# A change to a kernel

A Trainium2 kernel in raw Bass. Each change is traced through the code before it is run; then its result is given, and at the end why.

## The inputs

The reference program's inputs, by name, type and shape:

~~~text
x: float32 [64, 128, 256]
ctx_1024: float32 [64, 128, 256]
L0_xattn_W_q: float32 [256, 256]
L0_xattn_b_q: float32 [256]
L0_xattn_W_k: float32 [256, 256]
L0_xattn_b_k: float32 [256]
L0_xattn_W_v: float32 [256, 256]
L0_xattn_b_v: float32 [256]
L0_xattn_W_out: float32 [256, 256]
L0_xattn_b_out: float32 [256]
L0_ffn_W1: float32 [8, 256, 1024]
L0_ffn_b1: float32 [8, 1024]
L0_ffn_W2: float32 [8, 512, 256]
L0_ffn_b2: float32 [8, 256]
L0_ffn_Wr: float32 [256, 8]
L0_ffn_br: float32 [8]
~~~

## The kernel

This version passes the check below. Parts that the changes do not touch are left out, as marked.

~~~python
import math
from contextlib import ExitStack
import concourse.bass as bass
from concourse import mybir
F32 = mybir.dt.float32
F32R = mybir.dt.float32r
BF16 = mybir.dt.bfloat16
I32 = mybir.dt.int32
U32 = mybir.dt.uint32
ALU = mybir.AluOpType
ACT = mybir.ActivationFunctionType
AX_X = mybir.AxisListType.X
P = 128
D = 256
KC = D // P
H = 16
DH = D // H
E = 8
TOPK = 2
F = 512
FC = F // P
EPS = 1e-5
SCALE = DH ** -0.5
GB = 4
LB = 8
HC = 4
NCH = H // HC
ROW = 272
TOK, GATE = D, D + 1
EB = 2 * P
ET = EB // P
C_ID, C_TRI, C_ONE, C_I8, C_BASE, C_THR, C_BLK, C_T8, C_P, C_PAR, C_END = 0, 128, 256, 384, 392, 400, 464, 608, 672, 673, 675
C_BQ, C_BK, C_BV, C_WR, C_ALL = 675, 677, 679, 681, 700
DT = 32
LG, RK, CN = D, D + 32, D + 96
M = 12
def sizes(NB):
    T = NB * P
    REG = T + EB
    NBLK = (T * TOPK + E * (EB - 1)) // EB
    return T, REG, NBLK
def moe_layer(nc, x, ctxT, wqT, wkT, wvT, woT, bo, w1, b1, w2, b2, br, cst, out):
    NB = x.shape[0]
    T, REG, NT = sizes(NB)
    NI = NB // LB
    U = 4
    NTURN = -(-NT // U)
    NTH = T // EB
    HM = FC // 2
    EARLY = NB * 3 // 4
    assert NB % LB == 0 and NI >= 3 and M % U == 0 and EARLY % GB == 0
    assert (EARLY * P * TOPK - E * (EB - 1)) // EB >= M
    xs = nc.dram_tensor("routed_rows", (E * REG + EB, ROW), F32, kind="Internal").ap()
    def real(t):
        return 0 <= t < NB
    def count(t, per=1, done=None):
        return t * per + (per if done is None else done)
    def groups(t, per=1):
        return (t // GB + 1) * per
    def pairs(t, per=1):
        return (t // 2 + 1) * per
    def blk(i, u):
        return i * U + u
    def has(i, u):
        return not isinstance(i, int) or 0 <= i * U + u < NT
    def upto(i, u, per=1, done=None):
        return i * (U * per) + (u * per + (per if done is None else done))
    def upto2(i, u):
        return i * (U // 2 * 16) + (u // 2 + 1) * 16
    def turns(eng, slot, begun):
        for b in range(begun, M):
            slot(b // U, b % U)
        with eng.Fori(M // U, NTURN - 1) as i:
            for u in range(U):
                slot(i, u)
        for u in range(NT - U * (NTURN - 1)):
            slot(NTURN - 1, u)
    with ExitStack() as ctx:
        def sem(name):
            return ctx.enter_context(nc.semaphore(name))
        def sb(name, shape, dt):
            return ctx.enter_context(nc.sbuf_tensor(name, shape, dt))
        def overlaid(name, first, second):
            pair, need = [], 0
            for tiles in (first, second):
                with ExitStack() as part:
                    pair.append([part.enter_context(nc.sbuf_tensor(*tile)) for tile in tiles])
                need = max(need, sum(math.prod(shape[1:]) for _, shape, _ in tiles))
            sb(name, [P, need], F32)
            return pair
        bank = [ctx.enter_context(nc.psum_tensor(f"bank{i}", [P, 512], F32)) for i in range(8)]
        (w_in, x_in, c_in, xn, t_hi, t_lo, w_hi3, w_lo3), (w2l, w2h, xh, xl, yg) = overlaid(
            "inputs_then_w2",
            [("w_in", [P, 4, KC, D], F32), ("x_in", [P, LB, D], F32), ("ctx_T", [P, 2, KC, GB * P], F32), ("xn", [P, LB, D], F32),
# ... lines 95 to 189 left out
        b1r = sb("b1_rows", [E * 2 * FC, P], F32)
        b1T = sb("b1_columns", [P, E * 2 * FC], F32)
        b1c = sb("block_b1", [P, 2, 2 * FC], F32)
        b2r = sb("b2_rows", [P, E * D], F32)
        scratch = sb("table_scratch", [P, (E + 2) * NT], F32)
        cnt = sb("counts", [P, E], F32)
        nbk = sb("blocks_of", [P, E], F32)
        incl = sb("blocks_upto", [P, E], F32)
        flat = scratch[0:1, :]
        full = sb("full_blocks_of", [P, E], F32)
        part = sb("early_blocks_of", [P, E + 1], F32)
        skip = sb("rows_skipped", [P, E], F32)
        from0 = sb("early_rows_of_first", [P, 1], F32)
        pad_t = sb("idle_rows", [P, ET, ROW], F32)
        pad = pad_t[:]
        tab = sb("tables", [1, 2, NT], I32)
        prow = sb("idle_at", [1, E], I32)
        prf = sb("idle_at_f", [1, E], F32)
        w1r0 = sb("w1_raw0", [P, KC, 2 * F], F32)
        w1h0 = sb("w1_hi0", [P, KC, 2 * F], F32R)
        w1l0 = sb("w1_lo0", [P, KC, 2 * F], F32R)
        w1r, w1h, w1l = (w1r0, w1r1), (w1h0, w1h1), (w1l0, w1l1)
        xb = sb("block_rows", [P, 2, ET, ROW], F32)
        tk = sb("block_tokens", [P, U, ET], I32)
        gt = sb("block_gates", [P, U, ET], F32)
        s_cnt = sem("counts_summed"); s_cr = sem("counts_read"); s_padz = sem("idle_zeroed"); s_dum = sem("spare_rows_stored"); s_t = sem("table_step"); s_tab = sem("tables_done")
        s_b2 = sem("b2_rows_loaded"); s_bg = sem("block_b2_gated")
        s_b1l = sem("b1_rows_loaded"); s_b1t = sem("b1_transposed"); s_b1 = sem("b1_columns_copied")
        s_w2 = [sem(f"w2_expert{e}_loaded") for e in range(E)]; s_w2h = sem("w2_hi_done"); s_w2l = sem("w2_lo_done"); s_w2lp = sem("w2_lo_by_pool")
        s_pad = sem("idle_rows_ready"); s_pd = sem("idle_rows_stored")
        s_ld = [sem(f"block_loaded{k}") for k in range(2)]
        s_w1 = [sem(f"block_w1_loaded{k}") for k in range(2)]; s_w1h = sem("block_w1_hi"); s_w1l = sem("block_w1_lo")
        s_meta = sem("block_meta_read"); s_bT = sem("block_T_done"); s_bh = sem("block_hi_done"); s_bl = sem("block_lo_done")
        s_a = sem("up_a_done"); s_g = sem("up_g_done"); s_sa = sem("silu_done"); s_ac = sem("act_done")
        s_ah = sem("act_hi_done"); s_al = sem("act_lo_done"); s_y = sem("down_done"); s_yg = sem("y_gated_done")
        s_add = sem("rows_added"); s_turn = sem("add_turns")
        block = ctx.enter_context(nc.Block())
        @block.sync
        def _(sp):
            def load_x(t):
                if real(t - LB):
                    sp.wait_ge(s_xn, count(t - LB))
                sp.dma_start(x_in[:, t % LB, :], x[t]).then_inc(s_ldx[t % LB], 16)
            def load_c(g):
                if g >= 2:
                    sp.wait_ge(s_clo, KC * (g - 1))
                sp.dma_start(c_in[:, g % 2], ctxT[g]).then_inc(s_ldc[g % 2], 16)
            def before():
                for t in range(4):
                    load_x(t)
                sp.dma_start(consts[:], cst).then_inc(s_const, 16)
# ... lines 241 to 249 left out
            def slot(t):
                if real(t - 3):
                    sp.wait_ge(s_x2, count(t - 3))
                    sp.dma_start(out[(t - 3) * P:(t - 2) * P, :], x2[:, (t - 3) % 2, :]).then_inc(s_x2d[(t - 3) % 2], 16)
                if real(t - 1):
                    if real(t - 3):
                        sp.wait_ge(s_xb, count(t - 3))
                    sp.dma_start(xres[:, (t - 1) % 2, :], x[t - 1]).then_inc(s_ldr[(t - 1) % 2], 16)
                if real(t + 14):
                    load_x(t + 14)
                if t % GB == 0 and real(t + 3 * GB):
                    load_c(t // GB + 3)
                if real(t):
                    sp.wait_ge(s_mT, count(t))
                    for part in range(2):
                        sp.dma_start(nmr[part:part + 97:32, t % 2, :],
                                     nmT[H * part:H * (part + 1), t % 2, :]).then_inc(s_mrow[t % 2], 16)
            def load_rows(i, u):
                r = sp.value_load(tab[0:1, 1, bass.ds(blk(i, u), 1)], min_val=0, max_val=E * REG)
                if has(i, u - 2):
                    sp.wait_ge(s_bT, upto(i, u - 2))
                    sp.wait_ge(s_meta, upto(i, u - 2))
                sp.dma_start(xb[:, u % 2], xs[bass.ds(r, EB), :].rearrange("(t p) c -> p t c", p=P)).then_inc(s_ld[u % 2], 16)
            def load_w1(i, u):
                e = sp.value_load(tab[0:1, 0, bass.ds(blk(i, u), 1)], min_val=0, max_val=E - 1)
                if has(i, u - 2):
                    sp.wait_ge(s_w1h, upto(i, u - 2, KC))
                    sp.wait_ge(s_w1l, upto(i, u - 2, KC))
                sp.dma_start(w1r[u % 2][:], w1.rearrange("e k n -> (e k) n")[bass.ds(e * D, D), :]
                             .rearrange("(c p) n -> p c n", p=P)).then_inc(s_w1[u % 2], 16)
            def expert_slot(i, u):
                if has(i, u + 2):
                    if isinstance(i, int) and blk(i, u + 2) == M:
                        sp.wait_ge(s_tab, 2)
                        sp.wait_ge(s_sc, 16 * TOPK * NB)
                        sp.wait_ge(s_pd, 16 * E)
                    load_rows(i, u + 2)
                    load_w1(i, u + 2)
            def prepare(t):
# ... lines 289 to 295 left out
                if t == 62:
                    sp.wait_ge(s_tab, 1)
                    sp.wait_ge(s_free, EARLY)
                    load_w1(0, 0)
# ... lines 300 to 313 left out
        def _(pe):
            mm = nc.tensor.matmul
            def split3(dst, a_hi, a_lo, b_hi, b_lo):
                n = len(a_hi)
                for c in range(n):
                    mm(dst, a_hi[c], b_hi[c], start=(c == 0), stop=False)
                    mm(dst, a_hi[c], b_lo[c], start=False, stop=False)
                    last = mm(dst, a_lo[c], b_hi[c], start=False, stop=(c == n - 1))
                return last
            def to_T(t, bk):
                pe.wait_ge(s_xn, count(t))
                for c in range(KC):
                    last = nc.tensor.transpose(bk[:, c * P:(c + 1) * P], xn[:, t % LB, c * P:(c + 1) * P], ident)
                last.then_inc(s_xT, 1)
            def qk_proj(g, o, bk):
                par = g % 2
                if o == 0:
                    pe.wait_ge(s_xl, GB * (g + 1))
                if o == 2:
                    pe.wait_ge(s_clo, KC * (g + 1))
                w, c0, src = (0 if o < 2 else 1), (o % 2) * P, (0 if o < 2 else KC)
                split3(bk[:, :],
                       [w_hi[w][:, c, c0:c0 + P] for c in range(KC)], [w_lo[w][:, c, c0:c0 + P] for c in range(KC)],
                       [t_hi[:, par, src + c, :] for c in range(KC)], [t_lo[:, par, src + c, :] for c in range(KC)]
                       ).then_inc(s_qk, 1)
            def v_proj(t, bk):
                q, par = t % GB, (t // GB) % 2
                pe.wait_ge(s_clo, KC * (t // GB + 1))
                sl = slice(q * P, (q + 1) * P)
                split3(bk[:, 0:D],
                       [t_hi[:, par, KC + c, sl] for c in range(KC)], [t_lo[:, par, KC + c, sl] for c in range(KC)],
                       [w_hi[2][:, c, :] for c in range(KC)], [w_lo[2][:, c, :] for c in range(KC)]
                       ).then_inc(s_vm, 1)
# ... lines 347 to 448 left out
            def slot(t):
                q, g = t % GB, t // GB + 1
                if real(t):
                    scores(t)
                if t == 0:
                    to_T(LB, bank[6])
                    pe.wait_ge(s_bvr, 1)
                    for c in range(KC):
                        last = mm(bank[4][:, 0:D], ct[:, c].rearrange("p t m -> p (t m)"), w_in[:, 3, c, :],
                                  start=(c == 0), stop=(c == KC - 1))
                    last.then_inc(s_bvo, 1)
                    pe.wait_ge(s_set, 1)
                    pe.wait_ge(s_ones, 1)
                if real(GB * g):
                    if real(t - 1):
                        pe.wait_ge(s_mT, count(t - 1))
                    qk_proj(g, q, bank[5])
                squares_and_out(t)
                ranks_and_logits(t)
                if real(t - 1):
                    scores_T(t - 1)
                if real(t + 4):
                    if real(t - 3):
                        pe.wait_ge(s_x2, count(t - 3))
                    else:
                        pe.wait_ge(s_v, t + 4)
                    v_proj(t + 4, bank[7])
                if real(t):
                    pe.wait_ge(s_nm, count(t))
                    pe.wait_ge(s_ev, min(GB + t + 1, NB))
                    nc.tensor.transpose(bank[5][0:2 * H, 0:P // 2].bitcast(BF16),
                                        nm[:].rearrange("p t h -> p (t h)"), id_bf[:]).then_inc(s_mt, 1)
                if real(t - 1):
                    pv(t - 1, 0)
                    pv(t - 1, 1)
                if real(t + 9):
                    pe.wait_ge(s_xl, t + 9)
                    to_T(t + 9, bank[6])
                if real(t - 1):
                    pv(t - 1, 2)
                    pv(t - 1, 3)
            def rows_T(i, u):
                pe.wait_ge(s_ld[u % 2], upto2(i, u))
                if has(i, u - 1):
                    pe.wait_ge(s_bl, upto(i, u - 1))
                for c in range(KC):
                    for t in range(ET):
                        last = nc.tensor.transpose(bank[5][:, c * EB + t * P:c * EB + (t + 1) * P],
                                                   xb[:, u % 2, t, c * P:(c + 1) * P], ident)
                last.then_inc(s_bT, 1)
            def up(i, u, bk, half, side):
                k = u % 2
                for m in range(HM):
                    at = side * F + (HM * half + m) * P
                    dst = bk[:, m * EB:(m + 1) * EB]
                    for c in range(KC):
                        mm(dst, w1h[k][:, c, at:at + P], xh[:, k, c, :], start=(c == 0), stop=False)
                        mm(dst, w1h[k][:, c, at:at + P], xl[:, k, c, :], start=False, stop=False)
                        last = mm(dst, w1l[k][:, c, at:at + P], xh[:, k, c, :], start=False, stop=(c == KC - 1))
                return last
            def down(i, u, e):
                pe.wait_ge(s_al, upto(i, u, 2))
                for t in range(ET):
                    if has(i, u - 1):
                        pe.wait_ge(s_yg, upto(i, u - 1, ET, t + 1))
                    dst = bank[6 + t][:, 0:D]
                    for c in range(FC):
# ... lines 516 to 521 left out
            def expert(i, u):
                return pe.value_load(tab[0:1, 0, bass.ds(blk(i, u), 1)], min_val=0, max_val=E - 1)
            def up_half(i, u, half):
                if half == 0:
                    pe.wait_ge(s_bl, upto(i, u))
                    pe.wait_ge(s_w1l, upto(i, u, KC))
                if has(i, u - 1):
                    pe.wait_ge(s_sa, upto(i, u - 1, FC, HM * (half + 1)))
                up(i, u, bank[2 * half], half, 0).then_inc(s_a, 1)
                if has(i, u - 1):
                    pe.wait_ge(s_ac, upto(i, u - 1, FC, HM * (half + 1)))
                up(i, u, bank[2 * half + 1], half, 1).then_inc(s_g, 1)
            def expert_slot(i, u, between=None):
                up_half(i, u, 0)
                if has(i, u + 1):
                    rows_T(i, u + 1)
                if between is not None:
                    ranks_and_logits(between)
                up_half(i, u, 1)
                if has(i, u - 1):
                    if isinstance(i, int) and blk(i, u) == 1:
                        pe.wait_ge(s_w2l, E // 2)
                        pe.wait_ge(s_w2lp, E)
                        pe.wait_ge(s_x2, NB)
                    down(i, u - 1, expert(i, u - 1))
            def last(i, u):
                down(i, u - 1, expert(i, u - 1))
# ... lines 549 to 564 left out
        def _(act):
            def xT_hi(t, bk):
                q, par = t % GB, (t // GB) % 2
                act.wait_ge(s_xT, count(t))
                if q == 0 and real(t - LB):
                    act.wait_ge(s_qk, GB * (t // GB - 1))
                nc.scalar.activation(t_hi[:, par, 0:KC, q * P:(q + 1) * P],
                                     bk[:, 0:D].rearrange("p (c n) -> p c n", c=KC), ACT.Copy).then_inc(s_xh, 1)
            def ctx_hi(g, c):
                act.wait_ge(s_ldc[g % 2], (g // 2 + 1) * 16)
                act.wait_ge(s_vm, GB * (g - 1))
                nc.scalar.activation(t_hi[:, g % 2, KC + c, :], c_in[:, g % 2, c, :], ACT.Copy).then_inc(s_chi, 1)
# ... lines 577 to 591 left out
            def v_rows(t, bk):
                act.wait_ge(s_vm, count(t))
                if real(t - LB):
                    act.wait_ge(s_pv, count(t - LB, NCH))
                nc.scalar.activation(va[:, t % LB, :, 0:DH], bk[:, 0:D].rearrange("p (h d) -> p h d", h=H),
                                     ACT.Copy).then_inc(s_v, 1)
            def ln1_norm(t):
                k, h = (t // 2) % 2, t % 2
                act.wait_ge(s_rs1, pairs(t))
                if real(t - LB):
                    act.wait_ge(s_xT, count(t - LB))
                nc.scalar.activation(xn[:, t % LB, :], x_in[:, t % LB, :], ACT.Identity,
                                     bias=nb1[:, k, h:h + 1], scale=rs1[:, k, h:h + 1]).then_inc(s_xn, 1)
            def exps(t, b):
                act.wait_ge(s_st, count(t, NCH, b + 1))
                if real(t - 1):
                    act.wait_ge(s_pv, count(t - 1, NCH, b + 1))
                nc.scalar.activation(pT[:, b, :], bank[b][:, :], ACT.Exp, scale=SCALE).then_inc(s_exp, 1)
            def w_part_hi(n):
                act.wait_ge(s_wn[n], 16)
                nc.scalar.activation(w_hi[n], w_in[:, n], ACT.Copy).then_inc(s_wh, 1)
# ... lines 613 to 641 left out
            def slot(t):
                q, g = t % GB, t // GB + 1
                if real(t - 4):
                    act.wait_ge(s_rs2, count(t - 4))
                    if real(t - 4 - LB):
                        act.wait_ge(s_free, count(t - 4 - LB))
                    nc.scalar.activation(xr[:, (t - 4) % LB, 0:D], x2[:, t % 2, :], ACT.Identity,
                                         bias=nb2[:, t % 2:t % 2 + 1], scale=rs2[:, t % 2:t % 2 + 1]).then_inc(s_n2, 1)
                if real(t - 4):
                    act.wait_ge(s_t3, count(t - 4))
                    if real(t - 5):
                        act.wait_ge(s_lg, count(t - 5))
                    nc.scalar.activation(nT[:].rearrange("p c n -> p (c n)"), bank[4][:, 0:D], ACT.Copy).then_inc(s_nT, 1)
                if real(GB * g):
                    qk_out(g, q, bank[5])
                if q == 0 and real(t - 8):
                    act.wait_ge(s_gd, groups(t - 8))
                    nc.scalar.activation(ge[:], gd[:], ACT.Exp).then_inc(s_ge, 1)
                if 60 <= t < 64:
                    w2_hi(2 * (t - 60))
                    w2_hi(2 * (t - 60) + 1)
                if t == NB:
                    w1_hi(0, 0)
                if real(t - 1):
                    for b in range(NCH):
                        exps(t - 1, b)
                if real(t):
                    act.wait_ge(s_mt, count(t))
                    if real(t - 2):
                        act.wait_ge(s_mrow[t % 2], pairs(t - 2, 32))
                    nc.scalar.activation(nmT[:, t % 2, :], bank[5][0:2 * H, 0:P // 2].bitcast(BF16),
                                         ACT.Copy).then_inc(s_mT, 1)
                if real(t - 2):
                    act.wait_ge(s_cT, count(t - 2))
                    if real(t - 3):
                        act.wait_ge(s_out, count(t - 3))
                    nc.scalar.activation(ch[:], cT[:], ACT.Copy).then_inc(s_ch, 1)
                if real(t + 4):
                    v_rows(t + 4, bank[7])
                if real(t + 9):
                    xT_hi(t + 9, bank[6])
                if q % 2 == 0 and real(GB * (g + 1)):
                    ctx_hi(g + 1, q // 2)
                if real(t + 10):
                    ln1_norm(t + 10)
            def w2_hi(e):
                act.wait_ge(s_w2[e], 16)
                if e == 0:
                    act.wait_ge(s_vm, NB)
                sl = slice(e * FC * D, (e + 1) * FC * D)
                nc.scalar.activation(w2h[:, sl], w2l[:, sl].bitcast(F32), ACT.Copy).then_inc(s_w2h, 1)
            def w1_hi(i, u):
                act.wait_ge(s_w1[u % 2], upto2(i, u))
                if has(i, u - 2):
                    act.wait_ge(s_g, upto(i, u - 2, 2))
                for c in range(KC):
                    nc.scalar.activation(w1h[u % 2][:, c, :], w1r[u % 2][:, c, :], ACT.Copy).then_inc(s_w1h, 1)
            def x_hi(i, u):
                act.wait_ge(s_bT, upto(i, u))
                if has(i, u - 2):
                    act.wait_ge(s_g, upto(i, u - 2, 2))
                nc.scalar.activation(xh[:, u % 2].rearrange("p c n -> p (c n)"), bank[5][:, :], ACT.Copy).then_inc(s_bh, 1)
            def silu(i, u, half):
                act.wait_ge(s_a, upto(i, u, 2, half + 1))
                act.wait_ge(s_meta, upto(i, u))
                for m in range(HM):
                    c = HM * half + m
                    if has(i, u - 1):
                        act.wait_ge(s_ac, upto(i, u - 1, FC, c + 1))
                    nc.scalar.activation(sa[:, c, :], bank[2 * half][:, m * EB:(m + 1) * EB], ACT.Silu,
                                         bias=b1c[:, u % 2, c:c + 1]).then_inc(s_sa, 1)
            def gated_bias(i, u):
                if isinstance(i, int) and blk(i, u) == 0:
                    act.wait_ge(s_b2, 16)
                act.wait_ge(s_meta, upto(i, u))
                e = act.value_load(tab[0:1, 0, bass.ds(blk(i, u), 1)], min_val=0, max_val=E - 1)
                if has(i, u - 2):
                    act.wait_ge(s_yg, upto(i, u - 2, ET))
                for t in range(ET):
                    nc.scalar.activation(b2g[:, u % 2, t, :], b2r[:, bass.ds(e * D, D)], ACT.Copy,
                                         scale=gt[:, u % U, t:t + 1]).then_inc(s_bg, 1)
            def act_hi(i, u, half):
                act.wait_ge(s_ac, upto(i, u, FC, HM * (half + 1)))
                if has(i, u - 2):
                    act.wait_ge(s_y, upto(i, u - 2, ET))
                sl = slice(HM * half, HM * (half + 1))
                nc.scalar.activation(ah[:, u % 2, sl, :], ac[:, sl, :], ACT.Copy).then_inc(s_ah, 1)
            def expert_slot(i, u):
                first = isinstance(i, int) and blk(i, u) == 0
                if has(i, u + 1) and not first:
                    w1_hi(i, u + 1)
                silu(i, u, 0)
                act_hi(i, u, 0)
                gated_bias(i, u)
                silu(i, u, 1)
                if has(i, u + 1):
                    x_hi(i, u + 1)
                act_hi(i, u, 1)
                if first:
                    w1_hi(i, u + 1)
            def prepare(t):
                if 56 <= t < 60:
                    if t == 56:
                        act.wait_ge(s_xT, NB)
                        act.wait_ge(s_clo, KC * (NB // GB))
                    for e in range(2 * (t - 56), 2 * (t - 55)):
                        act.dma_start(w2l[:, e * FC * D:(e + 1) * FC * D].bitcast(F32).rearrange("p (c n) -> p c n", c=FC),
                                      w2[e].rearrange("(c p) n -> p c n", p=P)).then_inc(s_w2[e], 16)
                if t == NB:
                    x_hi(0, 0)
            def idle_rows(experts):
                for e in experts:
                    r = act.value_load(prow[0:1, e:e + 1], min_val=0, max_val=E * REG - EB)
                    act.dma_start(xs[bass.ds(r, EB), :].rearrange("(t p) c -> p t c", p=P), pad).then_inc(s_pd, 16)
            before()
            for t in range(NB + 1):
# ... lines 758 to 762 left out
            for k in range(GB + 1, GB + 1 + E // 2):
                expert_slot(k // U, k % U)
                if k == GB + 1:
                    act.wait_ge(s_tab, 2)
                idle_rows(range(2 * (k - GB - 1), 2 * (k - GB)))
            turns(act, expert_slot, GB + 1 + E // 2)
        @block.vector
        def _(dve):
            V = nc.vector
            def ln1_stats(t):
                n = pairs(t)
                for h in range(2):
                    dve.wait_ge(s_ldx[(t + h) % LB], (t // LB + 1) * 16)
                    V.bn_stats(st1[:, h, :], x_in[:, (t + h) % LB, :]).then_inc(s_st1, 1)
                dve.wait_ge(s_st1, 2 * n)
                if n > 1:
                    dve.wait_ge(s_rs1, n - 1)
                for h in range(2):
                    V.bn_aggr(mv1[:, h, :], st1[:, h, :]).then_inc(s_mv1, 1)
                dve.wait_ge(s_mv1, 2 * n)
                V.tensor_scalar(ve1[:], mv1[:, :, 1], EPS, None, ALU.add).then_inc(s_ve1, 1)
            def xT_lo(t, bk):
                q, par = t % GB, (t // GB) % 2
                dve.wait_ge(s_xh, count(t))
                V.tensor_tensor(t_lo[:, par, 0:KC, q * P:(q + 1) * P], bk[:, 0:D].rearrange("p (c n) -> p c n", c=KC),
                                t_hi[:, par, 0:KC, q * P:(q + 1) * P].bitcast(F32), ALU.subtract).then_inc(s_xl, 1)
            def maxima(t, b):
                dve.wait_ge(s_s, count(t, NCH, b + 1))
                V.tensor_reduce(mx[:, t % 2, HC * b:HC * (b + 1)], bank[b][:, :].rearrange("p (h k) -> p h k", h=HC),
                                AX_X, ALU.max).then_inc(s_mx, 1)
            def top2(t):
                n, b0 = groups(t), t % LB
                dve.wait_ge(s_lgt, count(t + GB - 1))
                for q in range(GB):
                    V.max(mx8[:, q, :], lg[:, b0 + q, :]).then_inc(s_top, 1)
                dve.wait_ge(s_top, n * GB)
                for q in range(GB):
                    V.max_index(ix8[:, q, :], mx8[:, q, :], lg[:, b0 + q, :]).then_inc(s_ix, 1)
                V.tensor_tensor(gd[:], mx8[:, :, 1], mx8[:, :, 0], ALU.subtract).then_inc(s_gd, 1)
            def onehots(t):
                n = groups(t)
                dve.wait_ge(s_ix, n * GB)
                V.tensor_copy(ixf[:], ix8[:, :, 0:TOPK]).then_inc(s_ixf, 1)
                dve.wait_ge(s_ixf, n)
                for k in range(TOPK):
                    last = V.tensor_tensor(oh[:, :, k, :], ixf[:, :, k:k + 1].to_broadcast([P, GB, E]),
                                           consts[:, C_I8:C_I8 + E].rearrange("p (o e) -> p o e", o=1).to_broadcast([P, GB, E]),
                                           ALU.is_equal)
                last.then_inc(s_oh, 1)
                dve.wait_ge(s_oh, n)
                V.tensor_tensor(mask[:], oh[:, :, 0, :], oh[:, :, 1, :], ALU.add).then_inc(s_mask, 1)
            def carry(t, q):
                if q == 0:
                    dve.wait_ge(s_mask, groups(t))
                    V.tensor_copy(cm[:, 0, :], cm[:, GB, :]).then_inc(s_carry, 1)
                dve.wait_ge(s_carry, groups(t, GB + 1) - (GB - q))
                V.tensor_tensor(cm[:, q + 1, :], cm[:, q, :], mask[:, q, :], ALU.add).then_inc(s_carry, 1)
            def gates(t, step):
                n = groups(t)
                if step == 0:
                    dve.wait_ge(s_ge, n)
                    V.tensor_scalar(gden[:], ge[:], 1.0, None, ALU.add).then_inc(s_gden, 1)
                if step == 1:
                    dve.wait_ge(s_gden, n)
                    V.reciprocal(g12[:, :, 0], gden[:]).then_inc(s_g1, 1)
                if step == 2:
                    dve.wait_ge(s_g1, n)
                    V.tensor_tensor(g12[:, :, 1], g12[:, :, 0], ge[:], ALU.mult).then_inc(s_g2, 1)
                if step == 3:
                    dve.wait_ge(s_g2, n)
                    for k in range(TOPK):
                        V.tensor_tensor(gg[:, :, k, :], oh[:, :, k, :], g12[:, :, k:k + 1].to_broadcast([P, GB, E]),
                                        ALU.mult).then_inc(s_gg, 1)
            def ranks(t):
                dve.wait_ge(s_rk, groups(t))
                V.tensor_tensor(tpos[:], bank[4][:, RK:RK + GB * E].rearrange("p (b e) -> p b e", b=GB),
                                consts[:, C_BASE:C_BASE + E].rearrange("p (o e) -> p o e", o=1).to_broadcast([P, GB, E]),
                                ALU.add).then_inc(s_tp, 1)
            def dests(t):
                n = groups(t)
                dve.wait_ge(s_tp, n)
                for k in range(TOPK):
                    V.tensor_tensor(dsel[:, :, k, :], oh[:, :, k, :], tpos[:], ALU.mult).then_inc(s_dsel, 1)
            def dest_sums(t):
                n = groups(t)
                dve.wait_ge(s_dsel, TOPK * n)
                V.tensor_reduce(dstf[:], dsel[:], AX_X, ALU.add).then_inc(s_dstf, 1)
            def row_ends(t):
                n = groups(t)
                b0, par = t % LB, (t // GB) % 2
                dve.wait_ge(s_dstf, n)
                if real(t - LB):
                    dve.wait_ge(s_free, count(t - LB + GB - 1))
                V.tensor_copy(dsti[:, par], dstf[:])
                dve.wait_ge(s_gg, TOPK * n)
                V.tensor_tensor(xr[:, b0:b0 + GB, GATE:GATE + E], gg[:, :, 0, :], gg[:, :, 1, :], ALU.add)
                V.tensor_copy(xr[:, b0:b0 + GB, TOK].bitcast(I32), tokf[:, b0:b0 + GB]).then_inc(s_route, 1)
                V.tensor_scalar(tokf[:, b0:b0 + GB], tokf[:, b0:b0 + GB], float(LB * P), None, ALU.add)
            def w_part_lo(n):
                dve.wait_ge(s_wh, n + 1)
                V.tensor_tensor(w_lo[n], w_in[:, n], w_hi[n].bitcast(F32), ALU.subtract).then_inc(s_wl, 1)
# ... lines 864 to 896 left out
            def logits_out(t):
                dve.wait_ge(s_lg, count(t))
                V.tensor_tensor(lg[:, t % LB, :], bank[4][:, LG:LG + E], brb[:], ALU.add).then_inc(s_lgt, 1)
            def read_counts(n):
                dve.wait_ge(s_cnt, n)
                V.tensor_copy(cnt[:], bank[4][:, CN:CN + E]).then_inc(s_cr, 1)
            def last_sums(t):
# ... lines 904 to 929 left out
                if real(u):
# ... lines 931 to 933 left out
                    dve.wait_ge(s_rs2, count(u - 1))
                    V.tensor_scalar(ve2[:], mv2[:, u % 2, 1:2], EPS, None, ALU.add).then_inc(s_ve2, 1)
            def last_routing(t):
                q = t % GB
# ... lines 938 to 958 left out
            def slot(t):
# ... lines 960 to 963 left out
                if real(t):
# ... lines 965 to 967 left out
                    if real(t - 1):
                        dve.wait_ge(s_mt, count(t - 1))
                    V.scalar_tensor_tensor(nm[:, 0, :], mx[:, t % 2, :], -1.0, zero[:], ALU.mult, ALU.add).then_inc(s_nmh, 1)
                if real(t - 2):
                    dve.wait_ge(s_ct, count(t - 2))
# ... lines 973 to 1020 left out
                if real(u):
                    dve.wait_ge(s_mv2, count(u))
                    if real(u - 1):
                        dve.wait_ge(s_rs2, count(u - 1))
                    V.tensor_scalar(ve2[:], mv2[:, u % 2, 1:2], EPS, None, ALU.add).then_inc(s_ve2, 1)
                if q == 1 and real(t - 9):
                    dest_sums(t - 9)
                    gates(t - 9, 3)
                    row_ends(t - 9)
                if q == 3 and real(t - 7):
                    top2(t - 7)
                if q == 0 and real(t - 8):
                    onehots(t - 8)
                    carry(t - 8, 0)
                    gates(t - 8, 0)
                    carry(t - 8, 1)
                    gates(t - 8, 1)
                    carry(t - 8, 2)
                if t % 2 == 1 and real(t + 11):
                    ln1_stats(t + 11)
                if q == 0 and real(t - 8):
                    carry(t - 8, 3)
            def w1_lo(i, u):
                for c in range(KC):
                    dve.wait_ge(s_w1h, upto(i, u, KC, c + 1))
                    V.tensor_tensor(w1l[u % 2][:, c, :], w1r[u % 2][:, c, :], w1h[u % 2][:, c, :].bitcast(F32),
                                    ALU.subtract).then_inc(s_w1l, 1)
            def meta(i, u):
                dve.wait_ge(s_ld[u % 2], upto2(i, u))
                if has(i, u - U):
                    dve.wait_ge(s_add, upto(i, u - U, 16 * ET))
                V.tensor_copy(tk[:, u % U, :], xb[:, u % 2, :, TOK].bitcast(I32))
                e = dve.value_load(tab[0:1, 0, bass.ds(blk(i, u), 1)], min_val=0, max_val=E - 1)
                for t in range(ET):
                    V.tensor_copy(gt[:, u % U, t:t + 1], xb[:, u % 2, t, bass.ds(e + GATE, 1)])
                V.tensor_copy(b1c[:, u % 2, :], b1T[:, bass.ds(e * (2 * FC), 2 * FC)]).then_inc(s_meta, 1)
            def x_lo(i, u):
                dve.wait_ge(s_bh, upto(i, u))
                V.tensor_tensor(xl[:, u % 2].rearrange("p c n -> p (c n)"), bank[5][:, :],
                                xh[:, u % 2].rearrange("p c n -> p (c n)").bitcast(F32), ALU.subtract).then_inc(s_bl, 1)
            def mult(i, u, half):
                dve.wait_ge(s_g, upto(i, u, 2, half + 1))
                if has(i, u - 1):
                    dve.wait_ge(s_ah, upto(i, u - 1, 2, half + 1))
                for m in range(HM):
                    c = HM * half + m
                    dve.wait_ge(s_sa, upto(i, u, FC, c + 1))
                    V.scalar_tensor_tensor(ac[:, c, :], bank[2 * half + 1][:, m * EB:(m + 1) * EB],
                                           b1c[:, u % 2, FC + c:FC + c + 1], sa[:, c, :], ALU.add, ALU.mult).then_inc(s_ac, 1)
            def act_lo(i, u, half):
                dve.wait_ge(s_ah, upto(i, u, 2, half + 1))
                sl = slice(HM * half, HM * (half + 1))
                V.tensor_tensor(al[:, u % 2, sl, :], ac[:, sl, :], ah[:, u % 2, sl, :].bitcast(F32),
                                ALU.subtract).then_inc(s_al, 1)
            def gate(i, u):
                dve.wait_ge(s_meta, upto(i, u))
                dve.wait_ge(s_bg, upto(i, u, ET))
                if has(i, u - 2):
                    dve.wait_ge(s_add, upto(i, u - 2, 16 * ET))
                for t in range(ET):
                    dve.wait_ge(s_y, upto(i, u, ET, t + 1))
                    V.scalar_tensor_tensor(yg[:, u % 2, t, :], bank[6 + t][:, 0:D], gt[:, u % U, t:t + 1],
                                           b2g[:, u % 2, t, :], ALU.mult, ALU.add).then_inc(s_yg, 1)
            steps = [0]
            def step(ins):
                steps[0] += 1
                ins.then_inc(s_t, 1)
                dve.wait_ge(s_t, steps[0])
            def over_blocks(ap, n):
                return ap.rearrange("p (o e) -> p o e", o=1).to_broadcast([1, n, E])
            def thresholds(op):
                scr = scratch[:, 0:E * NTH].rearrange("p (e k) -> p e k", e=E)
                step(V.tensor_tensor(scr, consts[:, C_THR:C_THR + NTH].rearrange("p (o k) -> p o k", o=1).to_broadcast([P, E, NTH]),
                                     cnt[:].rearrange("p (e o) -> p e o", o=1).to_broadcast([P, E, NTH]), op))
                return scr
            def sums_upto(dst, src):
                scr = scratch[:, 0:E * E].rearrange("p (e k) -> p e k", e=E)
                step(V.tensor_tensor(scr, consts[:, C_T8:C_T8 + E * E].rearrange("p (e k) -> p e k", e=E),
                                     src.rearrange("p (o k) -> p o k", o=1).to_broadcast([P, E, E]), ALU.mult))
                step(V.tensor_reduce(dst, scr, AX_X, ALU.add))
            def owners(n):
                scr = flat[:, 0:n * E].rearrange("p (b e) -> p b e", e=E)
                ej = flat[:, E * NT:E * NT + n]
                step(V.tensor_tensor(scr, consts[0:1, C_BLK:C_BLK + n].rearrange("p (b o) -> p b o", o=1).to_broadcast([1, n, E]),
                                     over_blocks(incl[0:1, :], n), ALU.is_ge))
                step(V.tensor_reduce(ej, scr, AX_X, ALU.add))
            def starts(n, at, shift):
                scr = flat[:, 0:n * E].rearrange("p (b e) -> p b e", e=E)
                ej, st = (flat[:, (E + k) * NT:(E + k) * NT + n] for k in range(2))
                step(V.tensor_tensor(scr, scr, over_blocks(skip[0:1, :], n), ALU.mult))
                step(V.tensor_reduce(st, scr, AX_X, ALU.add))
                step(V.scalar_tensor_tensor(st, consts[0:1, C_BLK:C_BLK + n], float(EB), st, ALU.mult, ALU.add))
                if shift:
                    step(V.tensor_scalar(st, st, from0[0:1, :], None, ALU.add))
                step(V.tensor_scalar(tab[:, 1, at:at + n], st, float(E * REG), None, ALU.min))
                step(V.tensor_scalar(tab[:, 0, at:at + n], ej, float(E - 1), None, ALU.min))
            def early_blocks():
                step(V.tensor_reduce(full[:], thresholds(ALU.is_le), AX_X, ALU.add))
                step(V.tensor_scalar(full[:], full[:], -1.0, None, ALU.add))
                sums_upto(incl[:], full[:])
            def early_shares():
                step(V.tensor_tensor(skip[:], incl[:], full[:], ALU.subtract))
                step(V.tensor_scalar(skip[:], skip[:], -1.0, float(M), ALU.mult, ALU.add))
                step(V.memset(part[:, E:E + 1], 0.0))
                step(V.scalar_tensor_tensor(part[:, 0:E], skip[:], 0.0, full[:], ALU.max, ALU.min))
                step(V.tensor_scalar(from0[:], part[:, 0:1], float(EB), None, ALU.mult))
                sums_upto(incl[:], part[:, 0:E])
            def early_owners():
                step(V.tensor_scalar(skip[:], part[:, 0:E], -float(EB), float(REG), ALU.mult, ALU.add))
                owners(M)
            def early_starts():
                starts(M, 0, False)
                dve.sem_inc(s_tab, 1)
            def late_tables():
                step(V.tensor_reduce(nbk[:], thresholds(ALU.is_lt), AX_X, ALU.add))
                step(V.tensor_tensor(nbk[:], nbk[:], part[:, 0:E], ALU.subtract))
                sums_upto(incl[:], nbk[:])
                step(V.tensor_tensor(skip[:], part[:, 1:E + 1], part[:, 0:E], ALU.subtract))
                step(V.tensor_tensor(skip[:], skip[:], nbk[:], ALU.subtract))
                step(V.tensor_scalar(skip[:], skip[:], float(EB), float(REG), ALU.mult, ALU.add))
                owners(NT - M)
                starts(NT - M, M, True)
                step(V.tensor_tensor(prf[:], cnt[0:1, :], consts[0:1, C_BASE:C_BASE + E], ALU.add))
                step(V.tensor_copy(prow[:], prf[:]))
                dve.sem_inc(s_tab, 1)
            def idle_tile():
                V.memset(pad, 0.0).then_inc(s_padz, 1)
                dve.wait_ge(s_padz, 1)
                for t in range(ET):
                    last = V.tensor_scalar(pad[:, t, TOK:TOK + 1].bitcast(I32), consts[:, C_P:C_P + 1], float(T + t * P), None, ALU.add)
                last.then_inc(s_pad, 1)
            def expert_slot(i, u, between=None):
                first = isinstance(i, int) and blk(i, u) == 0
                if has(i, u + 1) and not first:
                    w1_lo(i, u + 1)
                mult(i, u, 0)
                if has(i, u + 1):
                    meta(i, u + 1)
                if between is not None:
                    last_routing(between)
                act_lo(i, u, 0)
                mult(i, u, 1)
                if has(i, u + 1):
                    x_lo(i, u + 1)
                act_lo(i, u, 1)
                if first:
                    w1_lo(i, u + 1)
                if has(i, u - 1):
                    gate(i, u - 1)
# ... lines 1170 to 1202 left out
        def _(pool):
            G = nc.gpsimd
            def rstd(s_ve, s_pr, s_done, n, ve, mean, half, minus, rstd, shift):
                pool.wait_ge(s_ve, n)
                G.tensor_tensor(minus, zero[:, 0:half], mean, ALU.subtract).then_inc(s_pr, 1)
                G.tensor_tensor(rstd, ve, mhalf[:, 0:half], ALU.pow).then_inc(s_pr, 1)
                pool.wait_ge(s_pr, 2 * n)
                G.tensor_tensor(shift, minus, rstd, ALU.mult).then_inc(s_done, 1)
            def rstd1(t):
                n, k = pairs(t), (t // 2) % 2
                if n > 2:
                    pool.wait_ge(s_xn, 2 * (n - 2))
                rstd(s_ve1, s_pr1, s_rs1, n, ve1[:], mv1[:, :, 0], 2, nm1[:], rs1[:, k], nb1[:, k])
            def ctx_lo(g, c):
                pool.wait_ge(s_chi, KC * g + c + 1)
                G.tensor_tensor(t_lo[:, g % 2, KC + c, :], c_in[:, g % 2, c, :], t_hi[:, g % 2, KC + c, :].bitcast(F32),
                                ALU.subtract).then_inc(s_clo, 1)
            def free_rows(t):
                pool.wait_ge(s_sc, count(t, 16 * TOPK))
                pool.sem_inc(s_free, 1)
            def scatter(t):
                for k in range(TOPK):
                    G.indirect_dma_start(out=xs[:, :],
                                         out_offset=bass.IndirectOffsetOnAxis(
                                             ap=dsti[:, (t // GB) % 2, t % GB, k:k + 1], axis=0),
                                         in_=xr[:, t % LB, :], in_offset=None).then_inc(s_sc, 16)
            def ctx_first(g):
                pool.wait_ge(s_ldc[g % 2], 16)
                for c in range(KC):
                    G.tensor_copy(t_hi[:, g, KC + c, :], c_in[:, g, c, :]).then_inc(s_chi, 1)
                for c in range(KC):
                    ctx_lo(g, c)
            def before():
                G.memset(va[:].rearrange("p b h d -> p (b h d)"), 0.0).then_inc(s_zero, 1)
                pool.wait_ge(s_zero, 1)
                G.memset(va[:, :, :, DH:DH + 1], 1.0).then_inc(s_ones, 1)
                pool.wait_ge(s_zro, 1)
                rstd1(0)
                rstd1(2)
# ... lines 1242 to 1246 left out
                rstd1(10)
                pool.wait_ge(s_bo, 1)
            def slot(t):
                q, g = t % GB, t // GB + 1
                if real(t - 2):
                    u = t - 2
                    pool.wait_ge(s_ldr[u % 2], pairs(u, 16))
                    if real(u - 2):
                        pool.wait_ge(s_x2, count(u - 2))
                    G.tensor_tensor(xrb[:, u % 2, :], xres[:, u % 2, :], bob[:], ALU.add).then_inc(s_xb, 1)
                if q % 2 == 1 and real(GB * (g + 1)):
                    ctx_lo(g + 1, q // 2)
                if real(t - 11):
                    free_rows(t - 11)
                if real(t - 10):
                    pool.wait_ge(s_route, groups(t - 10))
                    scatter(t - 10)
                if real(t - 3):
                    u, k = t - 3, (t - 3) % 2
                    if real(u - 2):
                        pool.wait_ge(s_n2, count(u - 2))
                    rstd(s_ve2, s_pr2, s_rs2, count(u), ve2[:], mv2[:, k, 0:1], 1, nm2[:, k:k + 1],
                         rs2[:, k:k + 1], nb2[:, k:k + 1])
                if real(t - 2):
                    pool.wait_ge(s_ch, count(t - 2))
                    if real(t - 3):
                        pool.wait_ge(s_out, count(t - 3))
                    G.tensor_tensor(cl[:], cT[:], ch[:].bitcast(F32), ALU.subtract).then_inc(s_cl, 1)
                if t % 2 == 1 and real(t + 11):
                    rstd1(t + 11)
                if t == NB + GB + 1:
                    pool.wait_ge(s_route, NB // GB)
                    for b in range(NB - GB, NB):
                        scatter(b)
            def expert_slot(i, u):
                for t in range(ET):
                    pool.wait_ge(s_yg, upto(i, u, ET, t + 1))
                    if t == 0 and has(i, u - 1):
                        pool.wait_ge(s_add, upto(i, u - 1, 16 * ET))
                    pool.sem_inc(s_turn, 1)
                    nc.gpsimd.indirect_dma_start(out=out[:, :],
                                                 out_offset=bass.IndirectOffsetOnAxis(ap=tk[:, u % U, t:t + 1], axis=0),
                                                 in_=yg[:, u % 2, t, :], in_offset=None, compute_op=ALU.add).then_inc(s_add, 16)
            def w2_lo(e):
                pool.wait_ge(s_w2h, e + 1)
                for half in range(2):
                    at = (2 * e + half) * FC * D // 2
                    sl = slice(at, at + FC * D // 2)
                    G.tensor_tensor(w2l[:, sl], w2l[:, sl].bitcast(F32), w2h[:, sl].bitcast(F32), ALU.subtract).then_inc(s_w2lp, 1)
            before()
            for t in range(NB + 1):
                slot(t)
                if 60 <= t < 64:
                    w2_lo(2 * (t - 60) + 1)
            slot(NB + 1)
            slot(NB + 2)
            for i in range(2):
                pool.wait_ge(s_x2d[i], 16 * (NB // 2))
            pool.wait_ge(s_dum, 32)
            for k in range(GB - 1):
                expert_slot(k // U, k % U)
                slot(NB + 3 + k)
            turns(pool, expert_slot, GB - 1)
            pool.wait_ge(s_add, 16 * ET * NT)
_INS = ["x", "ctx_1024", "L0_xattn_W_q", "L0_xattn_W_k", "L0_xattn_W_v", "L0_xattn_W_out", "L0_xattn_b_out",
        "L0_ffn_W1", "L0_ffn_b1", "L0_ffn_W2", "L0_ffn_b2", "L0_ffn_br"]
_TRANSPOSED = ("L0_xattn_W_q", "L0_xattn_W_k", "L0_xattn_W_v", "L0_xattn_W_out")
def shape_constants(NB):
    import numpy as np
    T, REG, NBLK = sizes(NB)
    c = np.zeros((P, C_END), np.float32)
    r = np.arange(P)
    c[:, C_ID:C_ID + P] = np.eye(P)
    c[:, C_TRI:C_TRI + P] = r[:, None] < r[None, :]
    c[:, C_ONE:C_ONE + P] = 1
    c[:, C_I8:C_I8 + E] = np.arange(E)
    c[:, C_BASE:C_BASE + E] = np.arange(E) * REG
    c[:, C_THR:C_THR + NB // ET] = np.arange(NB // ET) * EB
    c[:, C_BLK:C_BLK + 144] = np.arange(144)
    e = np.arange(E)
    c[:, C_T8:C_T8 + E * E] = (e[None, :] <= e[:, None]).reshape(-1)
    c[:, C_P] = r
    for e in range(2):
        c[:, C_PAR + e] = (r // DH) % 2 == e
    return c
def kernel(**inputs):
    import numpy as _np
# ... lines 1334 to 1337 left out
    NB = inputs["x"].shape[0]
# ... lines 1339 to 1350 left out
    for name, a in laid.items():
        arrays[f"in_{name}"] = a
        args.append(nc.dram_tensor(f"in_{name}", a.shape, mybir.dt.from_np(a.dtype), kind="ExternalInput").ap())
    args.append(nc.dram_tensor("out_rows", (NB * P + EB, D), F32, kind="ExternalOutput").ap())
# ... lines 1355 to 1358 left out
~~~

## The check

Each version is built for the chip and then run in the instruction-level simulator with its race detector on. The run must end, and the outputs must be finite and agree with the reference within bounds. A version can fail by a data race, a semaphore race, a deadlock, NaN or inf, wrong values, a read of memory that it has not written, or a refusal by the build. The simulator fills memory that was never written with NaN and refuses most reads of bytes that still belong to an earlier tile.

## Change 1, to the kernel above

~~~diff
--- before.py
+++ after.py
@@ -65,8 +65,8 @@
         return not isinstance(i, int) or 0 <= i * U + u < NT
     def upto(i, u, per=1, done=None):
         return i * (U * per) + (u * per + (per if done is None else done))
-    def upto2(i, u):
-        return i * (U // 2 * 16) + (u // 2 + 1) * 16
+    def upto2(i, u, per=16):
+        return i * (U // 2 * per) + (u // 2 + 1) * per
     def turns(eng, slot, begun):
         for b in range(begun, M):
             slot(b // U, b % U)
@@ -202,7 +202,7 @@
         from0 = sb("early_rows_of_first", [P, 1], F32)
         pad_t = sb("idle_rows", [P, ET, ROW], F32)
         pad = pad_t[:]
-        tab = sb("tables", [1, 2, NT], I32)
+        tab = sb("tables", [1, 3, NT], I32)
         prow = sb("idle_at", [1, E], I32)
         prf = sb("idle_at_f", [1, E], F32)
         w1r0 = sb("w1_raw0", [P, KC, 2 * F], F32)
@@ -222,7 +222,7 @@
         s_meta = sem("block_meta_read"); s_bT = sem("block_T_done"); s_bh = sem("block_hi_done"); s_bl = sem("block_lo_done")
         s_a = sem("up_a_done"); s_g = sem("up_g_done"); s_sa = sem("silu_done"); s_ac = sem("act_done")
         s_ah = sem("act_hi_done"); s_al = sem("act_lo_done"); s_y = sem("down_done"); s_yg = sem("y_gated_done")
-        s_add = sem("rows_added"); s_turn = sem("add_turns")
+        s_add = [sem(f"rows_added{k}") for k in range(2)]; s_turn = sem("add_turns")
         block = ctx.enter_context(nc.Block())
         @block.sync
         def _(sp):
@@ -1048,7 +1048,7 @@
             def meta(i, u):
                 dve.wait_ge(s_ld[u % 2], upto2(i, u))
                 if has(i, u - U):
-                    dve.wait_ge(s_add, upto(i, u - U, 16 * ET))
+                    dve.wait_ge(s_add[u % 2], upto2(i, u - U, 16 * ET))
                 V.tensor_copy(tk[:, u % U, :], xb[:, u % 2, :, TOK].bitcast(I32))
                 e = dve.value_load(tab[0:1, 0, bass.ds(blk(i, u), 1)], min_val=0, max_val=E - 1)
                 for t in range(ET):
@@ -1076,7 +1076,7 @@
                 dve.wait_ge(s_meta, upto(i, u))
                 dve.wait_ge(s_bg, upto(i, u, ET))
                 if has(i, u - 2):
-                    dve.wait_ge(s_add, upto(i, u - 2, 16 * ET))
+                    dve.wait_ge(s_add[u % 2], upto2(i, u - 2, 16 * ET))
                 for t in range(ET):
                     dve.wait_ge(s_y, upto(i, u, ET, t + 1))
                     V.scalar_tensor_tensor(yg[:, u % 2, t, :], bank[6 + t][:, 0:D], gt[:, u % U, t:t + 1],
@@ -1114,6 +1114,10 @@
                     step(V.tensor_scalar(st, st, from0[0:1, :], None, ALU.add))
                 step(V.tensor_scalar(tab[:, 1, at:at + n], st, float(E * REG), None, ALU.min))
                 step(V.tensor_scalar(tab[:, 0, at:at + n], ej, float(E - 1), None, ALU.min))
+                step(V.memset(st[:, 0:1], 1.0))
+                step(V.tensor_tensor(st[:, 1:n], ej[:, 1:n], ej[:, 0:n - 1], ALU.not_equal))
+                step(V.scalar_tensor_tensor(st, ej, float(E), st, ALU.is_ge, ALU.max))
+                step(V.tensor_scalar(tab[:, 2, at:at + n], st, float(16 * ET), None, ALU.mult))
             def early_blocks():
                 step(V.tensor_reduce(full[:], thresholds(ALU.is_le), AX_X, ALU.add))
                 step(V.tensor_scalar(full[:], full[:], -1.0, None, ALU.add))
@@ -1278,15 +1282,25 @@
                     pool.wait_ge(s_route, NB // GB)
                     for b in range(NB - GB, NB):
                         scatter(b)
+            def added_in_front(i, u):
+                k = blk(i, u)
+                landed = upto2(i, u - 1, 16 * ET)
+                if isinstance(i, int) and k < 3:
+                    pool.wait_ge(s_add[(u - 1) % 2], landed)
+                    return
+                if isinstance(i, int) and k in (3, M):
+                    pool.wait_ge(s_tab, 1 if k == 3 else 2)
+                other_expert = pool.value_load(tab[0:1, 2, bass.ds(k, 1)], min_val=0, max_val=16 * ET)
+                pool.wait_ge(s_add[(u - 1) % 2], other_expert + (landed - 16 * ET))
             def expert_slot(i, u):
                 for t in range(ET):
                     pool.wait_ge(s_yg, upto(i, u, ET, t + 1))
                     if t == 0 and has(i, u - 1):
-                        pool.wait_ge(s_add, upto(i, u - 1, 16 * ET))
+                        added_in_front(i, u)
                     pool.sem_inc(s_turn, 1)
                     nc.gpsimd.indirect_dma_start(out=out[:, :],
                                                  out_offset=bass.IndirectOffsetOnAxis(ap=tk[:, u % U, t:t + 1], axis=0),
-                                                 in_=yg[:, u % 2, t, :], in_offset=None, compute_op=ALU.add).then_inc(s_add, 16)
+                                                 in_=yg[:, u % 2, t, :], in_offset=None, compute_op=ALU.add).then_inc(s_add[u % 2], 16)
             def w2_lo(e):
                 pool.wait_ge(s_w2h, e + 1)
                 for half in range(2):
@@ -1307,7 +1321,8 @@
                 expert_slot(k // U, k % U)
                 slot(NB + 3 + k)
             turns(pool, expert_slot, GB - 1)
-            pool.wait_ge(s_add, 16 * ET * NT)
+            for k in range(2):
+                pool.wait_ge(s_add[k], 16 * ET * ((NT + 1 - k) // 2))
 _INS = ["x", "ctx_1024", "L0_xattn_W_q", "L0_xattn_W_k", "L0_xattn_W_v", "L0_xattn_W_out", "L0_xattn_b_out",
         "L0_ffn_W1", "L0_ffn_b1", "L0_ffn_W2", "L0_ffn_b2", "L0_ffn_br"]
 _TRANSPOSED = ("L0_xattn_W_q", "L0_xattn_W_k", "L0_xattn_W_v", "L0_xattn_W_out")
~~~

### Trace

1. The hunks in order.
 - `upto2` gains `per=16`.
 - `tab` grows from `[1, 2, NT]` to `[1, 3, NT]`.
 - `s_add` becomes two semaphores, one per block parity.
 - `meta` and `gate` wait on `s_add[u % 2]` with `upto2(..., 16 * ET)`.
 - `starts` gains four steps that write `st` and `tab[:, 2, at:at + n]`.
 - Pool gets `added_in_front`, which reads row 2 of `tab` and waits on a computed value. The add increments `s_add[u % 2]`.
 - Pool's last wait becomes two waits.

2. Sizes. `w2_hi` at t = 60 waits `s_vm` for NB, and the `v_proj(t + 4)` of slot 59 is number 63, so NB = 64 fits. Then T = 8192, NT = (16384 + 2040) // 256 = 71, ET = 2, NTURN = 18. Pool's slots are 0 to 2 static, 3 to 11 static in `turns`, 12 to 67 in `Fori(3, 17)`, and 68 to 70 static. `tab` grows by 71 × 4 = 284 bytes per partition. The SBUF total cannot be formed with lines left out. One more semaphore is small against the 256 on the core, of which some are reserved.

3. Does `upto2` with per = 32 count the right blocks?
 - `meta` and `gate`, no shift: block 4i + u is preceded on its parity by 2i + u // 2 blocks, so its own landing is 64i + 32(u // 2 + 1). That matches.
 - `gate`, u = 0: `upto2(i, -2, 32)` = 64i + 0. Even blocks through 4i − 2 number 2i, so 64i. Correct.
 - `meta` is called with u + 1, so u may be 4: `upto2(i, 0, 32)` = 64i + 32, and even blocks through 4i number 2i + 1. Correct.
 - Pool, u = 0: `upto2(i, -1, 32)` = 64i + (−1 + 1)·32 = 64i on `s_add[(-1) % 2]` = `s_add[1]`. For block 4 that is 64, from blocks 1 and 3. Correct.
 - Pool's end: (72 // 2) = 36 even blocks and (71 // 2) = 35 odd ones make 71.

4. Which adds may now be in flight together? Block k waits `s_yg` for k before anything else. That increment comes from `gate(k)`, which first waits `s_add[u % 2]` for k − 2 landed. So Pool issues k only after k − 2 is fully in, and only k − 1 and k can overlap. They use different semaphores. The Trainium skill's DMA page says two DMAs in flight on one semaphore let a wait pass early. Here one parity holds only one block's two DMAs, and every wait that relies on them asks for the full 32. The relaxed wait, `landed - 16 * ET`, asks for k − 3, which landed before `yg` of k − 1 was written. No wait can be met by a mixture of increments.

5. Do blocks k − 1 and k touch the same rows of `out` when no wait separates them? The DMA page warns that an accumulate reads its destination and writes it later, so a write landing in between is lost. The wait is skipped only where row 2 is 0: `st[:, 1:n]` is `ej[1:n] != ej[0:n-1]`, then `max` with `ej >= 8`.
 - Same expert: a token's two choices are distinct experts, so it stands once in an expert's region. Its blocks are disjoint row ranges, by `st = C_BLK * EB + ...`.
 - Idle rows (tokens T to T + 255) begin at `cnt`, so only the last partial block of an expert holds them. The next block has another owner and gets 32.
 - Blocks past the end: `ej` is the unclamped sum, 8, so `is_ge` gives 1 and they wait, though they repeat the same spare tokens.
 - Column 0 of each table is set to 1 by the memset, so block 12, whose predecessor came from the early table, waits.
 The early blocks are floor(cnt / 256) per expert and so hold no idle rows. Disjoint in every unwaited pair.

6. Are the added DVE steps sound? In `starts`, `st` was used last by `tab[:, 1, ...]`, and `ej` is only read by `tab[:, 0, ...]`. `ej` at `E * NT` and `st` at `(E + 1) * NT` do not overlap. With n = 12: the memset writes `st[0]`, the compare writes 1 to 11, the combine reads all 12 in place, and the multiply by 32 converts to I32 as the `min` steps do. With n = 59 the same, inside NT = 71. Each is wrapped in `step`, which increments `s_t` and waits, so the same-engine read after write that the Trainium skill's VectorE page calls unsafe is held. All operands are SBUF on one partition.

7. Who writes row 2 before Pool reads it? For k = 3, `pool.wait_ge(s_tab, 1)` is emitted. For k = M = 12 the guard is `isinstance(i, int) and k in (3, M)`. But `turns` runs b only to 11 with an integer i, and block 12 runs in the `Fori` with a loop register. So the `s_tab` 2 wait is never emitted on Pool. Is the read of `tab[0:1, 2, 12]` then unordered?

8. Follow the other path. `expert_slot` waits `s_yg` for block 12 before calling `added_in_front`. That value is raised by DVE's `gate(12)`. ACT's slot k = 5 waits `s_tab` 2 before `idle_rows`, and its later slots feed DVE: `mult(6)` needs `s_sa` of block 6. So `late_tables`, on DVE's own queue, must have run before `gate(12)`; each of its steps was waited for by DVE through `s_t`. The chain late table → `s_t` → `gate(12)` → `s_yg` → Pool's read orders it. The missing wait is redundant. Static reads of columns 3 to 11 do not overlap the late write at 12 to 70.

9. Can the waits deadlock? `s_tab` 1 is needed by SP before block 0 loads, so at k = 3 it stands. Pool at block k waits at most for k − 1, already issued. DVE's `meta(k)` waits k − 4, and `gate(k-2)`, which comes later in its slot, waits the same k − 4. Block k − 4's `yg` was written two slots before. No cycle.

10. Buffers under the weaker order. `yg[:, u % 2]` is rewritten after k − 2 landed. `tk[:, u % U]` is rewritten after k − 4 landed, which also covers its offset reads. Both are held by `s_add[u % 2]`, the right parity since 2 and 4 are even.

11. Is the computed wait legal? `other_expert + (landed - 16 * ET)` adds a loaded value to a loop expression; waits with loop expressions and loaded values used in address sums both stand in the kernel. At block 12 it is 64·3 − 32 = 160, plus 32, never negative. A sum of two register values as a wait operand is a form not printed elsewhere. Whether left-out lines still name `s_add` as a single semaphore cannot be seen.

12. Weighing. The riskiest new access is the add of block k beside that of k − 1 into `out`. It is closed by the `not_equal` and `is_ge` steps, with `gate`'s wait for k − 2 bounding the overlap. The unemitted `s_tab` wait is covered by `s_yg`. What remains is the builder's treatment of the summed wait value and the unseen lines. The forecast is a pass.

Verdict before the run: it passes the check (chance of passing: 86 in 100).

### Result

The version passed the check.

## Why change 1 passed

A near version failed with a data race:

~~~text
RaceCondition: Single-core race (core 0)
READ(out_rows) without proper synchronization with prior op WRITE(out_rows) that updates rows_added1 to 1072, but this READ only waited on rows_added1 >= 1056. Both are SDMA packets (numbered per (queue, engine) ring, over the whole run, in the order their producers registered them): prior is packet #262 on SWDGE queue 0 (qPoolDynamic) engine 0; current is packet #264 on SWDGE queue 0 (qPoolDynamic) engine 0: same ring (engine 0), but no packet from #262 up to (not including) #264 carries DMB, and a bit on the later packet itself orders nothing before it. Remedy: DMB on the earlier packet (or  [cut]
[cut]
~~~

From that version to this one:

~~~diff
--- before.py
+++ after.py
@@ -1117,4 +1117,5 @@
                 step(V.memset(st[:, 0:1], 1.0))
                 step(V.tensor_tensor(st[:, 1:n], ej[:, 1:n], ej[:, 0:n - 1], ALU.not_equal))
+                step(V.scalar_tensor_tensor(st, ej, float(E), st, ALU.is_ge, ALU.max))
                 step(V.tensor_scalar(tab[:, 2, at:at + n], st, float(16 * ET), None, ALU.mult))
             def early_blocks():
~~~

The place most likely to break is the relaxed wait in `added_in_front`. With a table value of 0, block k's accumulate may run beside block k−1's, so their rows of `out` must differ. Within one expert they do: a token picks an expert at most once, and the blocks take disjoint row ranges. A change of owner gives 32 through `not_equal`.

Past the last real block, `ej` is 8 throughout, so `not_equal` gives 0 for every such block after the first. Yet `starts` clamps those blocks' rows to `E * REG`, so they load the same spare rows and likely the same destinations. The line with `float(E), st, ALU.is_ge, ALU.max` makes the value 1, then 32, and restores the full wait.

The near version lacks only that line. Its message fits block 68: `landed` is 17·64 = 1088, and with 0 added the wait is 1088 − 32 = 1056. The prior write raises `rows_added1` to 1072 = 1056 + 16, the first DMA of block 67. The message names no blocks, so this pair is likely, by arithmetic.

The deciding rule comes from the Trainium skill's DMA page: an accumulate must wait for an earlier DMA's semaphore on the same bytes, and sharing an engine does not order them. The message agrees.

On a chip. No chip run of this version is shown, and a pass in the simulator leaves that open.

The trace in hindsight. Step 5 decided it, with "`is_ge` gives 1 and they wait, though they repeat the same spare tokens". One false step: 5, "The early blocks are floor(cnt / 256) per expert". That is `full`; the early share `part` caps it, with `ALU.max, ALU.min`, at what is left of M = 12. The cap only removes blocks, so early blocks still hold no idle rows. Recounted and right: 71 blocks, 36 even and 35 odd, 160 at block 12, and the unemitted wait for `M`, covered through `s_yg`. Step 5 leans on left-out lines for the spare rows' contents; step 2's NB is inferred. The pass settles step 11's doubt about the summed wait value for the build and simulator, and about left-out uses of `s_add`.

To carry over. When a wait between accumulating DMAs is made conditional on "same owner means disjoint rows", check padding blocks past the last owner too: they can share an owner value and also the same destination rows.
